# Rescheduling of the hand-over from the first attention's tail to the second attention's first batch, across Pool, ScalarE, VectorE and TensorE

A Trainium2 kernel in raw Bass, reviewed for correctness before it was run.

## The reference

~~~python
import numpy as np
import jax
import jax.numpy as jnp
def _softmax(x, axis=-1):
    return jax.nn.softmax(x, axis=axis)
def _gelu(x):
    return jax.nn.gelu(x, approximate=True)
def _silu(x):
    return jax.nn.silu(x)
def _sigmoid(x):
    return jax.nn.sigmoid(x)
def _layernorm(x, axis=-1, eps=1e-05):
    m = jnp.mean(x, axis=axis, keepdims=True)
    v = jnp.var(x, axis=axis, keepdims=True)
    return (x - m) / jnp.sqrt(v + eps)
def _scatter_add(tgt, idx, src, axis=0):
    return tgt.at[idx].add(src)
def _segment_sum(src, seg, n):
    return jax.ops.segment_sum(src, seg, n)
kernel_name = 'mk_adaln_ffn_d1_seqx_r8_3cc887'
def setup_inputs(seed: int=0):
    np.random.seed(seed)
    _w = jnp.asarray
    def _rec_inputs():
        import jax
        import jax.numpy as jnp
        _rk = jax.random.key(seed)
        x = -0.0002928 + 1 * jax.random.normal(jax.random.fold_in(_rk, 1), (4, 256, 128), jnp.float32)
        _lenS = 256 - jax.random.randint(jax.random.fold_in(_rk, 7), (4,), 0, max(1, 256 // 4) + 1, jnp.int32)
        _lenS2 = 256 - jax.random.randint(jax.random.fold_in(_rk, 8), (4,), 0, max(1, 256 // 4) + 1, jnp.int32)
        cond_64 = -0.0184271 + 1.00439 * jax.random.normal(jax.random.fold_in(_rk, 12), (4, 64), jnp.float32)
        _validS = jnp.arange(256)[None, :] < _lenS[:, None]
        _validS2 = jnp.arange(256)[None, :] < _lenS2[:, None]
        _causal = jnp.tril(jnp.ones((256, 256), dtype=bool))
        mask_BxS_bf1 = jnp.ones((4, 256), dtype=bool)
        return (x, cond_64, mask_BxS_bf1)
    x, cond_64, mask_BxS_bf1 = _rec_inputs()
    def _L0_cond_setup():
        import jax, jax.numpy as jnp
        import numpy as np
        DIM = 128
        HEADS = 16
        DIM_HEAD = 64
        SCALE = 8.0
        def ln(x, g, eps=1e-05):
            mean = x.mean(axis=-1, keepdims=True)
            var = ((x - mean) ** 2).mean(axis=-1, keepdims=True)
            return (x - mean) * jax.lax.rsqrt(var + eps) * g
        def l2norm(t):
            n = jnp.maximum(jnp.linalg.norm(t, axis=-1, keepdims=True), 1e-12)
            return t / n
        def rel_pos_bias(n, w0, b0, g0, w1, b1, g1, w2, b2, dtype):
            pos = jnp.arange(-n + 1, n, dtype=dtype)[:, None]
            h = jax.nn.silu(ln(pos @ w0 + b0, g0))
            h = jax.nn.silu(ln(h @ w1 + b1, g1))
            h = h @ w2 + b2
            i = jnp.arange(n)
            idx = i[:, None] - i[None, :] + n - 1
            bias = h[idx]
            return jnp.transpose(bias, (2, 0, 1))
        key = jax.random.key(seed)
        ks = jax.random.split(key, 16)
        b, n = (2, 256)
        inner = HEADS * DIM_HEAD
        s = 0.02
        return {'x': jax.random.normal(ks[0], (b, n, DIM), jnp.float32), 'mask': jnp.ones((b, n), dtype=bool), 'g_norm': jnp.ones((DIM,), jnp.float32), 'Wq': jax.random.normal(ks[1], (DIM, inner), jnp.float32) * s, 'Wkv': jax.random.normal(ks[2], (DIM, 2 * DIM_HEAD), jnp.float32) * s, 'q_scale': jnp.ones((DIM_HEAD,), jnp.float32), 'k_scale': jnp.ones((DIM_HEAD,), jnp.float32), 'null_kv': jax.random.normal(ks[3], (2, DIM_HEAD), jnp.float32), 'null_attn_bias': jax.random.normal(ks[4], (HEADS,), jnp.float32), 'w0': jax.random.normal(ks[5], (1, DIM), jnp.float32) * s, 'b0': jnp.zeros((DIM,), jnp.float32), 'g0': jnp.ones((DIM,), jnp.float32), 'w1': jax.random.normal(ks[6], (DIM, DIM), jnp.float32) * s, 'b1': jnp.zeros((DIM,), jnp.float32), 'g1': jnp.ones((DIM,), jnp.float32), 'w2': jax.random.normal(ks[7], (DIM, HEADS), jnp.float32) * s, 'b2': jnp.zeros((HEADS,), jnp.float32), 'Wout': jax.random.normal(ks[8], (inner, DIM), jnp.float32) * s, 'g_out': jnp.ones((DIM,), jnp.float32)}
    _L0_cond_all = _L0_cond_setup()
    _L0_cond_in = {k: v for k, v in _L0_cond_all.items() if k in ('g_norm', 'Wq', 'Wkv', 'q_scale', 'k_scale', 'null_attn_bias', 'w0', 'b0', 'g0', 'w1', 'b1', 'g1', 'w2', 'b2', 'Wout', 'g_out')}
    del _L0_cond_all
    def _L0_ffn_setup():
        import jax, jax.numpy as jnp
        import numpy as np
        DIM = 128
        HEADS = 16
        HD = DIM // HEADS
        M = 32
        E = 4
        K = 2
        HID = 256
        MID = 256
        LB = 0.01
        EPS = 1.1920929e-07
        def _rms(x, w):
            return x * jax.lax.rsqrt(jnp.mean(x * x, axis=-1, keepdims=True) + EPS) * w
        def _gelu(x):
            return jax.nn.gelu(x, approximate=False)
        key = jax.random.key(seed)
        ks = jax.random.split(key, 20)
        d = DIM
        w = lambda k, s: jax.random.normal(k, s, jnp.float32) * 0.02
        return {'x': jax.random.normal(ks[0], (4, 128, d), jnp.float32), 'n1_w': jnp.ones((d,), jnp.float32), 'n2_w': jnp.ones((d,), jnp.float32), 'wq': w(ks[1], (d, d)), 'wk': w(ks[2], (d, d)), 'wv': w(ks[3], (d, d)), 'wo': w(ks[4], (d, d)), 'qn_w': jnp.ones((HD,), jnp.float32), 'kn_w': jnp.ones((HD,), jnp.float32), 'gate_w': w(ks[5], (E, d)), 'e0_up': w(ks[6], (HID, d)), 'e0_down': w(ks[7], (d, HID)), 'e1_w1': w(ks[8], (HID, d)), 'e1_w2': w(ks[9], (HID, d)), 'e1_down': w(ks[10], (d, HID)), 'e2_l1': w(ks[11], (MID, d)), 'e2_l2': w(ks[12], (HID, MID)), 'e2_l3': w(ks[13], (MID, HID)), 'e2_l4': w(ks[14], (d, MID)), 'e3_down': w(ks[15], (d, d)), 'e3_up': w(ks[16], (HID, d)), 'e3_out': w(ks[17], (d, HID))}
    _L0_ffn_all = _L0_ffn_setup()
    _L0_ffn_in = {k: v for k, v in _L0_ffn_all.items() if k in ('n1_w', 'n2_w', 'wq', 'wk', 'wv', 'wo', 'qn_w', 'kn_w', 'gate_w', 'e0_up', 'e0_down', 'e1_w1', 'e1_w2', 'e1_down', 'e2_l1', 'e2_l2', 'e2_l3', 'e2_l4', 'e3_down', 'e3_up', 'e3_out')}
    del _L0_ffn_all
    return {'x': x, 'cond_64': cond_64, 'mask_BxS_bf1': mask_BxS_bf1, 'L0_cond_g_norm': _L0_cond_in['g_norm'], 'L0_cond_Wq': _L0_cond_in['Wq'], 'L0_cond_Wkv': _L0_cond_in['Wkv'], 'L0_cond_q_scale': _L0_cond_in['q_scale'], 'L0_cond_k_scale': _L0_cond_in['k_scale'], 'L0_cond_null_attn_bias': _L0_cond_in['null_attn_bias'], 'L0_cond_w0': _L0_cond_in['w0'], 'L0_cond_b0': _L0_cond_in['b0'], 'L0_cond_g0': _L0_cond_in['g0'], 'L0_cond_w1': _L0_cond_in['w1'], 'L0_cond_b1': _L0_cond_in['b1'], 'L0_cond_g1': _L0_cond_in['g1'], 'L0_cond_w2': _L0_cond_in['w2'], 'L0_cond_b2': _L0_cond_in['b2'], 'L0_cond_Wout': _L0_cond_in['Wout'], 'L0_cond_g_out': _L0_cond_in['g_out'], 'L0_ffn_n1_w': _L0_ffn_in['n1_w'], 'L0_ffn_n2_w': _L0_ffn_in['n2_w'], 'L0_ffn_wq': _L0_ffn_in['wq'], 'L0_ffn_wk': _L0_ffn_in['wk'], 'L0_ffn_wv': _L0_ffn_in['wv'], 'L0_ffn_wo': _L0_ffn_in['wo'], 'L0_ffn_qn_w': _L0_ffn_in['qn_w'], 'L0_ffn_kn_w': _L0_ffn_in['kn_w'], 'L0_ffn_gate_w': _L0_ffn_in['gate_w'], 'L0_ffn_e0_up': _L0_ffn_in['e0_up'], 'L0_ffn_e0_down': _L0_ffn_in['e0_down'], 'L0_ffn_e1_w1': _L0_ffn_in['e1_w1'], 'L0_ffn_e1_w2': _L0_ffn_in['e1_w2'], 'L0_ffn_e1_down': _L0_ffn_in['e1_down'], 'L0_ffn_e2_l1': _L0_ffn_in['e2_l1'], 'L0_ffn_e2_l2': _L0_ffn_in['e2_l2'], 'L0_ffn_e2_l3': _L0_ffn_in['e2_l3'], 'L0_ffn_e2_l4': _L0_ffn_in['e2_l4'], 'L0_ffn_e3_down': _L0_ffn_in['e3_down'], 'L0_ffn_e3_up': _L0_ffn_in['e3_up'], 'L0_ffn_e3_out': _L0_ffn_in['e3_out']}
def reference(x, cond_64, mask_BxS_bf1, L0_cond_g_norm, L0_cond_Wq, L0_cond_Wkv, L0_cond_q_scale, L0_cond_k_scale, L0_cond_null_attn_bias, L0_cond_w0, L0_cond_b0, L0_cond_g0, L0_cond_w1, L0_cond_b1, L0_cond_g1, L0_cond_w2, L0_cond_b2, L0_cond_Wout, L0_cond_g_out, L0_ffn_n1_w, L0_ffn_n2_w, L0_ffn_wq, L0_ffn_wk, L0_ffn_wv, L0_ffn_wo, L0_ffn_qn_w, L0_ffn_kn_w, L0_ffn_gate_w, L0_ffn_e0_up, L0_ffn_e0_down, L0_ffn_e1_w1, L0_ffn_e1_w2, L0_ffn_e1_down, L0_ffn_e2_l1, L0_ffn_e2_l2, L0_ffn_e2_l3, L0_ffn_e2_l4, L0_ffn_e3_down, L0_ffn_e3_up, L0_ffn_e3_out):
    import jax
    import jax.numpy as jnp
    def _L0_cond_ref(x, mask, g_norm, Wq, Wkv, q_scale, k_scale, null_kv, null_attn_bias, w0, b0, g0, w1, b1, g1, w2, b2, Wout, g_out):
        import jax, jax.numpy as jnp
        import numpy as np
        DIM = 128
        HEADS = 16
        DIM_HEAD = 64
        SCALE = 8.0
        def ln(x, g, eps=1e-05):
            mean = x.mean(axis=-1, keepdims=True)
            var = ((x - mean) ** 2).mean(axis=-1, keepdims=True)
            return (x - mean) * jax.lax.rsqrt(var + eps) * g
        def l2norm(t):
            n = jnp.maximum(jnp.linalg.norm(t, axis=-1, keepdims=True), 1e-12)
            return t / n
        def rel_pos_bias(n, w0, b0, g0, w1, b1, g1, w2, b2, dtype):
            pos = jnp.arange(-n + 1, n, dtype=dtype)[:, None]
            h = jax.nn.silu(ln(pos @ w0 + b0, g0))
            h = jax.nn.silu(ln(h @ w1 + b1, g1))
            h = h @ w2 + b2
            i = jnp.arange(n)
            idx = i[:, None] - i[None, :] + n - 1
            bias = h[idx]
            return jnp.transpose(bias, (2, 0, 1))
        b, n, _ = x.shape
        xn = ln(x, g_norm)
        q = (xn @ Wq).reshape(b, n, HEADS, DIM_HEAD).transpose(0, 2, 1, 3)
        kv = xn @ Wkv
        k, v = (kv[..., :DIM_HEAD], kv[..., DIM_HEAD:])
        nk = jnp.broadcast_to(null_kv[0], (b, 1, DIM_HEAD))
        nv = jnp.broadcast_to(null_kv[1], (b, 1, DIM_HEAD))
        k = jnp.concatenate([nk, k], axis=1)
        v = jnp.concatenate([nv, v], axis=1)
        q = l2norm(q) * q_scale
        k = l2norm(k) * k_scale
        sim = jnp.einsum('bhid,bjd->bhij', q, k) * SCALE
        bias = rel_pos_bias(n, w0, b0, g0, w1, b1, g1, w2, b2, q.dtype)
        null_bias = jnp.broadcast_to(null_attn_bias[:, None, None], (HEADS, n, 1))
        attn_bias = jnp.concatenate([null_bias, bias], axis=-1)
        sim = sim + attn_bias
        neg = -jnp.finfo(sim.dtype).max
        causal = jnp.triu(jnp.ones((n, n + 1), dtype=bool), k=2)
        sim = jnp.where(causal, neg, sim)
        m = jnp.pad(mask, ((0, 0), (1, 0)), constant_values=True)[:, None, None, :]
        sim = jnp.where(m, sim, neg)
        attn = jax.nn.softmax(sim, axis=-1)
        out = jnp.einsum('bhij,bjd->bhid', attn, v)
        out = out.transpose(0, 2, 1, 3).reshape(b, n, HEADS * DIM_HEAD)
        return ln(out @ Wout, g_out)
    def _L0_ffn_ref(x, n1_w, n2_w, wq, wk, wv, wo, qn_w, kn_w, gate_w, e0_up, e0_down, e1_w1, e1_w2, e1_down, e2_l1, e2_l2, e2_l3, e2_l4, e3_down, e3_up, e3_out):
        import jax, jax.numpy as jnp
        import numpy as np
        DIM = 128
        HEADS = 16
        HD = DIM // HEADS
        M = 32
        E = 4
        K = 2
        HID = 256
        MID = 256
        LB = 0.01
        EPS = 1.1920929e-07
        def _rms(x, w):
            return x * jax.lax.rsqrt(jnp.mean(x * x, axis=-1, keepdims=True) + EPS) * w
        def _gelu(x):
            return jax.nn.gelu(x, approximate=False)
        B, T, C = x.shape
        h = _rms(x, n1_w)
        heads = lambda w_: (h @ w_.T).reshape(B, T, HEADS, HD).transpose(0, 2, 1, 3)
        q = _rms(heads(wq), qn_w)
        k = _rms(heads(wk), kn_w)
        v = heads(wv)
        scores = jnp.einsum('bhqd,bhkd->bhqk', q, k) * HD ** (-0.5)
        causal = jnp.tril(jnp.ones((T, T), bool))
        scores = jnp.where(causal[None, None], scores, -jnp.inf)
        attn = jax.nn.softmax(scores, axis=-1)
        ao = jnp.einsum('bhqk,bhkd->bhqd', attn, v).transpose(0, 2, 1, 3).reshape(B, T, C) @ wo.T
        ao = ao.at[:, :, :M].set(0.0)
        x = x + ao
        xf = _rms(x, n2_w).reshape(-1, C)
        N = xf.shape[0]
        logits = jnp.nan_to_num(xf @ gate_w.T)
        probs = jax.nn.softmax(logits, axis=-1)
        topv, topi = jax.lax.top_k(probs, K)
        topv = topv / (topv.sum(-1, keepdims=True) + 1e-08)
        wts = jnp.zeros((N, E), x.dtype).at[jnp.arange(N)[:, None], topi].add(topv)
        o0 = _gelu(xf @ e0_up.T) @ e0_down.T
        o1 = jax.nn.silu(xf @ e1_w1.T) * (xf @ e1_w2.T) @ e1_down.T
        o2 = _gelu(_gelu(_gelu(xf @ e2_l1.T) @ e2_l2.T) @ e2_l3.T) @ e2_l4.T
        o3 = _gelu(_gelu(xf @ e3_down.T) @ e3_up.T) @ e3_out.T
        moe = wts[:, 0:1] * o0 + wts[:, 1:2] * o1 + wts[:, 2:3] * o2 + wts[:, 3:4] * o3
        moe = moe.reshape(B, T, C).at[:, :, :M].set(0.0)
        return x + moe
    x = x + _L0_ffn_ref(_L0_cond_ref(x, mask_BxS_bf1, L0_cond_g_norm, L0_cond_Wq, L0_cond_Wkv, L0_cond_q_scale, L0_cond_k_scale, cond_64, L0_cond_null_attn_bias, L0_cond_w0, L0_cond_b0, L0_cond_g0, L0_cond_w1, L0_cond_b1, L0_cond_g1, L0_cond_w2, L0_cond_b2, L0_cond_Wout, L0_cond_g_out), L0_ffn_n1_w, L0_ffn_n2_w, L0_ffn_wq, L0_ffn_wk, L0_ffn_wv, L0_ffn_wo, L0_ffn_qn_w, L0_ffn_kn_w, L0_ffn_gate_w, L0_ffn_e0_up, L0_ffn_e0_down, L0_ffn_e1_w1, L0_ffn_e1_w2, L0_ffn_e1_down, L0_ffn_e2_l1, L0_ffn_e2_l2, L0_ffn_e2_l3, L0_ffn_e2_l4, L0_ffn_e3_down, L0_ffn_e3_up, L0_ffn_e3_out)
    return x
_drawn_inputs = setup_inputs
def setup_inputs(seed=0):
    import zlib
    import numpy as np
    out = dict(_drawn_inputs(seed))
    spreads = {'L0_cond_g_norm': (1.0, 0.2),
     'L0_cond_q_scale': (1.0, 0.2),
     'L0_cond_k_scale': (1.0, 0.2),
     'L0_cond_b0': (0.0, 0.588),
     'L0_cond_g0': (1.0, 0.6),
     'L0_cond_b1': (0.0, 0.389),
     'L0_cond_g1': (1.0, 0.6),
     'L0_cond_b2': (0.0, 0.497),
     'L0_cond_g_out': (1.0, 0.2),
     'L0_ffn_n1_w': (1.0, 0.6),
     'L0_ffn_n2_w': (1.0, 0.6),
     'L0_ffn_qn_w': (1.0, 0.6),
     'L0_ffn_kn_w': (1.0, 0.6)}
    factors = {'L0_ffn_wq': 8.0,
     'L0_ffn_wk': 8.0,
     'L0_ffn_wo': 2.735,
     'L0_ffn_gate_w': 8.0,
     'L0_ffn_e0_up': 8.0,
     'L0_ffn_e0_down': 8.0,
     'L0_ffn_e1_w1': 8.0,
     'L0_ffn_e1_w2': 8.0,
     'L0_ffn_e1_down': 8.0,
     'L0_ffn_e2_l1': 8.0,
     'L0_ffn_e2_l2': 8.0,
     'L0_ffn_e2_l3': 8.0,
     'L0_ffn_e2_l4': 8.0,
     'L0_ffn_e3_down': 8.0,
     'L0_ffn_e3_up': 8.0,
     'L0_ffn_e3_out': 8.0}
    for name, (base, spread) in spreads.items():
        noise = np.random.default_rng([zlib.crc32(name.encode()), seed]).standard_normal(out[name].shape)
        drawn = base * np.exp(spread * noise) if base else spread * noise
        out[name] = jnp.asarray(drawn.astype(out[name].dtype))
    for name, factor in factors.items():
        out[name] = (out[name] * factor).astype(out[name].dtype)
    return out
~~~

## The kernel before

This version passed the check below.

Parts that the change does not touch are left out, as marked.

~~~python
from contextlib import ExitStack
import concourse.bass as bass
from concourse import mybir
F32 = mybir.dt.float32
BF16 = mybir.dt.bfloat16
U8 = mybir.dt.uint8
ALU = mybir.AluOpType
ACT = mybir.ActivationFunctionType
AX = mybir.AxisListType
P = 128
B, S, D = 4, 256, 128
T = S // P
H, DH = 16, 64
M = H // 2
HD = D // H
HID = 256
E = 4
SLOT = (0, 1, 0, 0, 1, 0)
PART_STEPS = 8
GROUPS = ((0, 2 * T, 0), (2 * T, T, 3072), (3 * T, T, 3072))
OFF = 32
DN = D - OFF
KEYS = S + 1
GT = 3 * P
EPS = 1.1920929e-07
FAR = 1e30
ROOM = 60.0
C_GN, C_N1, C_N2, C_QS, C_KS, C_NK, C_QN, C_KN = range(8)
R_GO, R_W0, R_B0, R_G0, R_B1, R_G1 = (D * i for i in range(6))
R_QS, R_KS, R_NV = (6 * D + DH * i for i in range(3))
R_QN, R_KN = 6 * D + 3 * DH, 6 * D + 3 * DH + HD
R_ALL = R_KN + HD
A_KK, A_V, A_W1, A_W2 = 0, P, P + DH, 2 * P + DH
A_Q = A_W2 + H
A_O = A_Q + H * DH
A_ALL = A_O + M * D
W_QKV = 0
W_O = W_QKV + 3 * D
W_G = W_O + DN
# ... lines 40 to 47 left out
W_DN = W_U3 + HID
W_ALL = W_DN + E * 2 * DN
def adaln_ffn(nc, x_d, cols_d, rows_d, small_d, mask_d, wa_d, wb_d, out_d):
    with ExitStack() as ctx:
        def sb(name, shape, dt=F32):
            return ctx.enter_context(nc.sbuf_tensor(name, shape, dt))
        def ps(name, shape):
            return ctx.enter_context(nc.psum_tensor(name, shape, F32))
        def sem(name):
            return ctx.enter_context(nc.semaphore(name))
        table_d = nc.dram_tensor("bias_table", (H, GT), F32, kind="Internal").ap()
        qinv_d = nc.dram_tensor("q_inverse_norms", (B, P, S), F32, kind="Internal").ap()
        null_d = nc.dram_tensor("null_weights", (H, S), F32, kind="Internal").ap()
        zinv_d = nc.dram_tensor("softmax_inverse_sums", (B, P, S), F32, kind="Internal").ap()
# ... lines 62 to 181 left out
        names = """ld_x ld_cols ld_rows ld_small ld_mask ld_wa ld_wb
# ... lines 183 to 188 left out
            kf_ready vf_ready ocm_ready qk_chunk qk_x exp_done px_exp px_ready mult_done pv_done z_done o_evac
            zmax_done zinv_ready zinv_stored zinv_spread on_ready y_done y_parts y_stat y_var y_rstd y_norm x2_done
            r_stat r_var r_rstd h2_ready h2_turned hT2_ready qkv_done raw_ready sq2_ready s64_ready r64_ready qkn_ready
            v2_done sq_x_ready p3_dve
            v2f_ready operands_zeroed part_done parts_ready parts_turned operands2_ready qk2_chunk exp2_done pv2_done o2_evac o2_turned ao_ready ao_turned
            aoT_ready wo_done x3_done p4_dve
# ... lines 195 to 213 left out
        def _(sp):
# ... lines 215 to 221 left out
            def spread_queries(b):
                sp.wait_ge(s["qinv_ready"], b + 1)
                sp.dma_start(qinv_d[b], qin[:, b]).then_inc(s["qinv_stored"], 16)
                sp.wait_ge(s["qinv_stored"], 16 * (b + 1))
                if not isinstance(b, int):
                    sp.wait_ge(s["q_done"], b)
                for g in range(2):
# ... lines 229 to 264 left out
        def _(pool):
# ... lines 266 to 283 left out
            pool.affine_select(out=tri[:], in_=tri[:], compare_op=ALU.is_ge, fill=0.0, base=-1,
                               pattern=[[1, E], [-1, E]], channel_multiplier=0).then_inc(s["consts"], 1)
            def rstd(var, eps, ve_, out, ready, done, count, base):
                pool.wait_ge(ready, base + 1)
                pool.tensor_tensor(ve_, var, eps[:, 0:var.shape[1]], ALU.add).then_inc(count, 1)
                pool.wait_ge(count, base + 1)
                pool.tensor_tensor(out, ve_, minus_half[:, 0:var.shape[1]], ALU.pow).then_inc(done, 1)
            pool.wait_ge(s["consts"], 1)
            rstd(mv_x[:, :, 1], ln_eps, ve_x[:], rs_x[:], s["x_stat"], s["x_rstd"], s["x_var"], 0)
            rstd(bmv[:, :, 1], ln_eps, bve[:], brs[:], s["bias_var"], s["bias_rstd"], s["bias_pool"], 0)
            for buf in (vn, px, table, ebx, zeros, keo, v2f):
                pool.memset(buf[:], 0.0)
            pool.tensor_copy(ident_bf[:], ident[:])
            pool.tensor_copy(later_bf[:], later[:]).then_inc(s["cleared"], 1)
            rstd(bmv[:, :, 1], ln_eps, bve[:], brs[:], s["bias_var"], s["bias_rstd"], s["bias_pool"], 1)
            def queries(b):
                pool.wait_ge(s["qinv_spread"], 64 * (b + 1))
                pool.tensor_tensor(qt[:, b], qt[:, b], spread[:], ALU.mult).then_inc(s["q_done"], 1)
            def operands(b):
                pool.wait_ge(s["keo_done"], 2 * (b + 1))
                pool.wait_ge(s["vn_done"], T)
                pool.wait_ge(s["mask_ready"], 1)
                pool.wait_ge(s["qk_chunk"], 6 * b)
                pool.wait_ge(s["qk_x"], b)
                pool.tensor_copy(kf[:], keo[:, b]).then_inc(s["kf_ready"], 1)
                pool.wait_ge(s["z_done"], 2 * b)
                pool.tensor_copy(vf[:], vn[:, b])
                pool.tensor_tensor(ocm[:], sum_rows[:, None, :, :].to_broadcast([P, 3, 4, 32]),
                                   mask[:, b, :, None, None].to_broadcast([P, 3, 4, 32]), ALU.mult).then_inc(s["vf_ready"], 1)
            def normalised(b):
                pool.wait_ge(s["zinv_spread"], 64 * (b + 1))
                pool.wait_ge(s["o_evac"], 2 * (b + 1))
                pool.wait_ge(s["y_done"], b)
                pool.tensor_tensor(on[:], o_raw[:], spread[:], ALU.mult).then_inc(s["on_ready"], 1)
                rstd(mv[:, :, 1], ln_eps, ve[:], rs[:], s["y_stat"], s["y_rstd"], s["y_var"], b)
            pool.memset(parts[:], 0.0)
            queries(0)
            operands(0)
            with pool.Fori(1, B - 1) as b:
                queries(b)
            operands(1)
            queries(B - 1)
            normalised(0)
            operands(2)
            normalised(1)
            def group_rstd(i):
                n = GROUPS[i][1]
                rstd(sum_sq[:, 0:n], rms_eps, ve_rms[:, 0:n], rs_rms[:, 0:n], s["r_stat"], s["r_rstd"], s["r_var"], i)
            def values2_in_place(b):
                pool.wait_ge(s["pv2_done"], 2 * b)
                pool.tensor_copy(v2f[:, :, :, 0:HD], v2[:, b]).then_inc(s["v2f_ready"], 1)
            operands(B - 1)
            group_rstd(0)
            pool.wait_ge(s["qk_chunk"], 6 * (B - 1))
            pool.memset(qt[:, 1], 0.0).then_inc(s["operands_zeroed"], 1)
            normalised(B - 2)
            group_rstd(1)
            pool.wait_ge(s["v2_done"], 1)
            values2_in_place(0)
            normalised(B - 1)
            group_rstd(2)
            pool.wait_ge(s["v2_done"], 3)
            with pool.Fori(1, B) as b:
                values2_in_place(b)
            for h in range(2):
                rstd(sum_sq[:], rms_eps, ve_rms[:], rs_rms[:], s["f_stat"], s["f_rstd"], s["f_var"], h)
                pool.wait_ge(s["x3_done"], 2 * (h + 1))
                pool.tensor_tensor(quarter(x, h), quarter(x, h), quarter(x2, h), ALU.add).then_inc(s["xs_ready"], 1)
        @block.scalar
        def _(act):
            nc_ = nc.scalar
            def bias_tanh(layer):
                act.wait_ge(s["bias_tanh_in"], layer + 1)
                nc_.activation(ht, hb, ACT.Tanh, scale=0.5).then_inc(s["bias_tanh"], 1)
            def bias_table():
                act.wait_ge(s["bias_top"], 1)
                nc_.activation(table[:, P - 1:P - 1 + S], mb[0:H, S:2 * S], ACT.Exp, bias=top[:, 3:4]).then_inc(s["table_ready"], 1)
                nc_.activation(null_row[:], zeros[0:H, :], ACT.Exp, bias=top[:, 0:1]).then_inc(s["null_ready"], 1)
            def norms(b):
                def queries(g):
                    act.wait_ge(s["q_proj"], 2 * b + g + 1)
                    nc_.activation(qsq[:, 4 * g:4 * g + 4], halves(sc[:, 1024 * g:1024 * (g + 1)], 4), ACT.Square).then_inc(s["qsq_ready"], 1)
                    nc_.copy(qt[:, b, 4 * g:4 * g + 4], halves(sc[:, 1024 * g:1024 * (g + 1)], 4)).then_inc(s["q_raw"], 1)
                queries(0)
                act.wait_ge(s["k_proj"], b + 1)
                nc_.activation(ksq[:, 0:P - 1], oa[:, 0:P - 1], ACT.Square)
                nc_.activation(ksq[:, P:KEYS], oa[:, P:KEYS], ACT.Square).then_inc(s["ksq_ready"], 1)
                act.wait_ge(s["keo_done"], 2 * b)
                nc_.copy(kr[:, 0:P - 1], oa[:, 0:P - 1])
                nc_.copy(kr[:, P:KEYS], oa[:, P:KEYS]).then_inc(s["kr_ready"], 1)
                queries(1)
                if isinstance(b, int):
                    bias_table()
                    nc_.preload_act_table(ACT.Sqrt)
# ... lines 378 to 391 left out
            nc_.preload_act_table(ACT.Exp)
            def group_read(i):
                first, n, at = GROUPS[i]
                act.wait_ge(s["qkv_done"], i + 1)
                group = halves(banks[:, at:at + 512 * n], n)
                nc_.copy(raw_of(qk_raw, i), group[:, :, 0:2 * D]).then_inc(s["raw_ready"], 1)
                nc_.copy(v2[:, first // T:(first + n) // T].rearrange("p b t h d -> p (b t) (h d)"), group[:, :, 2 * D:3 * D]).then_inc(s["v2_done"], 1)
                act.wait_ge(s["raw_ready"], i + 1)
                nc_.activation(raw_of(sq2, i), raw_of(qk_raw, i), ACT.Square).then_inc(s["sq2_ready"], 1)
            def group_roots(i):
# ... lines 402 to 404 left out
                nc_.preload_act_table(ACT.Exp)
            def exps(b, last=False):
                def chunk(c):
                    act.wait_ge(s["qk_chunk"], 6 * b + c + 1)
                    if not (isinstance(b, int) and b == 0):
                        act.wait_ge(s["z_done"], 2 * b - 1 + c // 3)
                    nc_.activation(pb[c], sc[:, 1024 * (c % 2):1024 * (c % 2 + 1)], ACT.Exp,
# ... lines 412 to 414 left out
                    act.wait_ge(s["on_ready"], b)
                    nc_.copy(o_raw[:, 4 * g:4 * g + 4], halves(oa, 4)).then_inc(s["o_evac"], 1)
                chunk(0)
                chunk(1)
                act.wait_ge(s["qk_x"], b + 1)
                nc_.activation(px[0:2], mb[0:2, 0:32].rearrange("p (e m q) -> p e m q", e=2, m=M), ACT.Exp,
                               bias=shift1[0:2, 3:4]).then_inc(s["px_exp"], 1)
                chunk(2)
                chunk(3)
                chunk(4)
                evacuate(0)
                chunk(5)
                if last:
                    group_read(0)
                    group_roots(0)
                evacuate(1)
            exps(0)
            with act.Fori(1, B - 1) as b:
                exps(b)
            exps(B - 1, True)
            def chunk2(b, c):
                act.wait_ge(s["qk2_chunk"], 6 * b + c + 1)
                if not (isinstance(b, int) and b == 0):
                    act.wait_ge(s["pv2_done"], 2 * b - 1 + c // 3)
                nc_.activation(pb[c], sc[:, 1024 * SLOT[c]:1024 * (SLOT[c] + 1)], ACT.Exp, bias=shift2[:, 3:4]).then_inc(s["exp2_done"], 1)
            def evacuate2(b, g):
                act.wait_ge(s["pv2_done"], 2 * b + g + 1)
                act.wait_ge(s["o2_turned"], b)
                nc_.copy(o2s[:, g], oa[:, 512 * g:512 * (g + 1)]).then_inc(s["o2_evac"], 1)
            def turned(b):
                act.wait_ge(s["ao_turned"], b + 1)
                nc_.copy(aoT[:], tm[:, 0:S]).then_inc(s["aoT_ready"], 1)
            def second_group(b, group=None):
                chunk2(b, 3)
                if group:
                    group_read(group)
                chunk2(b, 4)
                evacuate2(b, 0)
                chunk2(b, 5)
                evacuate2(b, 1)
                if group:
                    group_roots(group)
            for c in range(3):
                chunk2(0, c)
            second_group(0, 1)
            group_read(2)
            group_roots(2)
            with act.Fori(1, B) as b:
                for c in range(3):
                    chunk2(b, c)
                turned(b - 1)
                second_group(b)
            def unit(b, n, out, func=ACT.Gelu, scale=1.0, width=512):
                act.wait_ge(s["u_done"], 8 * b + n + 1)
                src = sc[:, 512 * (n % 4):512 * (n % 4) + width]
                nc_.activation(out, src if width < 512 else halves(src, 2), func, scale=scale).then_inc(s["u_act"], 1)
            def first_units(b):
                unit(b, 0, h2a)
                unit(b, 1, h3a, width=S)
                act.wait_ge(s["down_done"], 2 * b)
                unit(b, 2, h0)
                unit(b, 3, h2b)
            def last_units(b):
                unit(b, 4, th1, ACT.Tanh, 0.5)
                unit(b, 6, h3b)
                unit(b, 7, h2c)
            nc_.preload_act_table(ACT.Gelu)
            first_units(0)
            turned(B - 1)
            last_units(0)
            act.wait_ge(s["gates"], 7)
            nc_.activation(ga[2][:], lg[:], ACT.Exp).then_inc(s["gate_exp"], 1)
            nc_.preload_act_table(ACT.Gelu)
            with act.Fori(1, B) as b:
# ... lines 489 to 491 left out
        def _(dve):
# ... lines 493 to 628 left out
            def group_gain(i):
                n = GROUPS[i][1]
                dve.wait_ge(s["h2_turned"], i + 1)
                v.tensor_scalar(hT2[:, 0:D * n], (zb if i else mb)[:, 0:D * n], cols[:, C_N1:C_N1 + 1], D ** 0.5, ALU.mult, ALU.mult).then_inc(s["hT2_ready"], 1)
            def group_head_sums(i):
                n = GROUPS[i][1]
# ... lines 635 to 638 left out
            def group_normalised(i):
# ... lines 640 to 648 left out
                dve.wait_ge(s["qkn_ready"], i + 1)
            def weigh(b, tail, last=False):
                def chunk(c):
                    g, k = divmod(c, 3)
                    dve.wait_ge(s["exp_done"], 6 * b + c + 1)
                    if k < 2:
                        p, w = pb[c].rearrange("p (e m i) -> p e m i", e=2, m=2), eb0[:, :, 4 * g + 2 * k:4 * g + 2 * k + 2]
                    else:
                        p, w = pb[c].rearrange("p (e m i) -> p e m i", e=2, m=4), eb1[:, :, 4 * g:4 * g + 4]
                    v.tensor_tensor(p, p, w, ALU.mult).then_inc(s["mult_done"], 1)
# ... lines 659 to 674 left out
                if last:
                    group_normalised(0)
                    split(0)
                elif tail:
                    norm_y(b - 1)
                dve.wait_ge(s["z_done"], 2 * b + 2)
                v.tensor_scalar(zmx[:], zb[:, 0:S], 1e-37, None, ALU.max).then_inc(s["zmax_done"], 1)
                dve.wait_ge(s["zmax_done"], b + 1)
                dve.wait_ge(s["zinv_stored"], 16 * b)
                v.reciprocal(zin[:], zmx[:]).then_inc(s["zinv_ready"], 1)
            def norm_y(b):
                dve.wait_ge(s["y_done"], b + 1)
                for t in range(T):
# ... lines 688 to 695 left out
                for t in range(T):
                    last = v.tensor_scalar(yn[:, t], mb[:, S + D * t:S + D * (t + 1)], mv[:, t, 0:1], rs[:, t:t + 1], ALU.subtract, ALU.mult)
                last.then_inc(s["y_norm"], 1)
                dve.wait_ge(s["y_norm"], b + 1)
                v.tensor_tensor(tiles(x2, b), yn[:], row(R_GO)[:, None, :].to_broadcast([P, T, D]), ALU.mult).then_inc(s["x2_done"], 1)
            v.memset(v2f[:, :, :, HD:HD + 1], 1.0).then_inc(s["p4_dve"], 1)
            def split(b):
# ... lines 703 to 727 left out
                part(v.tensor_tensor(pq[:, :, 4], rest[:, 1], pq[:, :, 3], ALU.subtract))
                after(k2)
                v.tensor_tensor(pk[:, :, 0], rest[:, 2], pk[:, :, 1], ALU.subtract).then_inc(s["parts_ready"], 1)
                assert n[0] == PART_STEPS
            weigh(0, False)
            with dve.Fori(1, B - 1) as b:
                weigh(b, True)
            weigh(B - 1, True, True)
            def operands_out(b, g):
                dve.wait_ge(s["parts_turned"], 2 * b + g + 1)
                v.tensor_copy(qT2[:, 4 * g:4 * g + 4], halves(turned_bf[:, 0:1024], 4))
                for e in range(2):
                    r = slice(DH * e, DH * (e + 1))
                    last = v.tensor_copy(kT2[r, e, 4 * g:4 * g + 4], halves(turned_bf[r, 1024:2048], 4))
                last.then_inc(s["operands2_ready"], 1)
            def weighted_outputs(b):
                dve.wait_ge(s["o2_turned"], b + 1)
                view = tm.rearrange("p (n r k) -> p n r k", n=2 * 4, r=4)
                v.reciprocal(rz2[:], view[:, :, :, HD:HD + 1]).then_inc(s["p4_dve"], 1)
                dve.wait_ge(s["p4_dve"], b + 2)
                v.tensor_tensor(ao[:].rearrange("p t (g r d) -> p (t g) r d", g=4, r=4), view[:, :, :, 0:HD],
                                rz2[:].to_broadcast([P, 2 * 4, 4, HD]), ALU.mult).then_inc(s["ao_ready"], 1)
            def add_attention(b):
                dve.wait_ge(s["wo_done"], b + 1)
                v.tensor_tensor(tiles(x2, b)[:, :, OFF:D], tiles(x2, b)[:, :, OFF:D],
                                halves(tm[:, 512:512 + T * DN], T), ALU.add).then_inc(s["x3_done"], 1)
            dve.wait_ge(s["operands_zeroed"], 1)
            operands_out(0, 0)
            operands_out(0, 1)
            split(1)
            norm_y(B - 2)
            group_sums(1)
            operands_out(1, 0)
            group_scaled(1)
            group_gain(1)
            norm_y(B - 1)
            group_sums(2)
            operands_out(1, 1)
            group_scaled(2)
            group_head_sums(1)
            group_gain(2)
            group_normalised(1)
            split(2)
            group_head_sums(2)
            group_normalised(2)
            for b in range(1, B - 1):
                weighted_outputs(b - 1)
                operands_out(b + 1, 0)
                add_attention(b - 1)
                operands_out(b + 1, 1)
                if b + 2 < B:
                    split(b + 2)
            weighted_outputs(B - 2)
            add_attention(B - 2)
            def gate_inputs(h, turned, logits):
                dve.wait_ge(s["x3_done"], 2 * h + 2)
                square_sums(4 * h, 4, s["f_stat"])
                dve.wait_ge(s["f_rstd"], h + 1)
                over_rms(4 * h, 4, s["f_ready"])
                dve.wait_ge(s["f_turned"], h + 1)
                v.tensor_scalar(xfT[:, 2 * h:2 * h + 2], halves(turned, 2), cols[:, C_N2:C_N2 + 1], D ** 0.5, ALU.mult, ALU.mult).then_inc(s["xfT_ready"], 1)
                dve.wait_ge(s["gate_done"], h + 1)
                v.tensor_copy(quarter(lg, h), halves(logits, 4)).then_inc(s["lg_ready"], 1)
            def silu_expert(b):
                dve.wait_ge(s["u_act"], 7 * b + 5)
                v.scalar_tensor_tensor(si1, th1, 1.0, halves(sc[:, 0:512], 2), ALU.add, ALU.mult).then_inc(s["silu_a"], 1)
                dve.wait_ge(s["silu_a"], b + 1)
                dve.wait_ge(s["u_done"], 8 * b + 6)
                dve.wait_ge(s["down_done"], 2 * b)
                v.tensor_tensor(h1, si1, halves(sc[:, 512:1024], 2), ALU.mult).then_inc(s["h1_ready"], 1)
# ... lines 798 to 807 left out
            NT = B * T
# ... lines 809 to 851 left out
        def _(pe):
# ... lines 853 to 858 left out
            def values_of(h):
                pe.wait_ge(s["xb_ready"], h + 1)
                wv = wa[:, A_V:A_V + DH]
                for i in range(T):
                    xkb, at = xk[:, T * h + i], 512 * h + 3 * DH * i
                    mm(oa[:, at:at + DH], xkb[:, 0:P], wv, start=True, stop=False)
                    mm(oa[:, at:at + DH], last_row[:], rows[0:1, R_NV:R_NV + DH], start=False, stop=True)
                    mm(oa[:, at + DH:at + 2 * DH], xkb[:, P:2 * P], wv, start=True, stop=True)
                    last = mm(oa[0:2, at + 2 * DH:at + 3 * DH], xkb[:, S - 1:KEYS], wv, start=True, stop=True)
# ... lines 868 to 883 left out
            def project(b):
                def queries(g):
                    if not (isinstance(b, int) and b == 0):
                        pe.wait_ge(s["q_raw"], 2 * b - 1 + g)
                    for m in range(4 * g, 4 * g + 4):
# ... lines 889 to 913 left out
            def scores(b, c):
                g, k = divmod(c, 3)
                if not (isinstance(b, int) and 6 * b + c < 2):
                    pe.wait_ge(s["exp_done"], 6 * b + c - 1)
                for e in range(2):
                    if k < 2:
                        m0 = 4 * g + 2 * k
                        lhs, rhs = kf[:, e, 0:P], qt[:, b, m0:m0 + 2]
                    else:
                        lhs, rhs = kf[:, e, P:2 * P], qt[:, b, 4 * g:4 * g + 4, P:S]
                    out = sc[:, 1024 * (c % 2) + 512 * e:1024 * (c % 2) + 512 * (e + 1)]
                    last = mm(out.rearrange("p (m i) -> p m i", m=rhs.shape[1]), lhs, rhs, start=True, stop=True)
                last.then_inc(s["qk_chunk"], 1)
            def extra_scores(b):
                if not (isinstance(b, int) and b < 2):
                    pe.wait_ge(s["y_norm"], b - 1)
                for e in range(2):
                    last = mm(mb[0:2, 16 * e:16 * (e + 1)].rearrange("p (m q) -> p m q", q=2), kf[:, e, S - 1:KEYS],
                              qt[:, b, :, P - 1:S:P], start=True, stop=True)
                last.then_inc(s["qk_x"], 1)
            def values(b, g):
# ... lines 935 to 939 left out
                for k in range(2):
                    for part in range(3):
                        for e in range(2):
# ... lines 943 to 945 left out
                                rhs = pb[3 * g + k][:, 512 * e:512 * (e + 1)]
                            elif part == 1:
                                out, rhs = by_pair[:, :, P:S], late[:, e, 2 * k:2 * k + 2]
                            else:
                                out, rhs = by_pair[:, :, P - 1:S:P], px[:, e, 4 * g + 2 * k:4 * g + 2 * k + 2]
                            last = mm(out, vf[:, part], rhs, start=(part == 0), stop=(part == 2))
                last.then_inc(s["pv_done"], 1)
            def sums(b, g):
                if g == 0:
                    pe.wait_ge(s["zmax_done"], b)
                late = pb[3 * g + 2].rearrange("p (e m i) -> p e m i", e=2, m=4)
                for e in range(2):
                    for part in range(3):
                        for r in range(4):
                            out = zb[32 * r:32 * (r + 1), 0:S]
                            if part == 0:
                                rhs = pb[3 * g + r // 2][:, 512 * e + S * (r % 2):512 * e + S * (r % 2 + 1)]
                            elif part == 1:
                                out, rhs = out[:, P:S], late[:, e, r]
                            else:
                                out, rhs = out[:, P - 1:S:P], px[:, e, 4 * g + r]
                            last = mm(out, ocm[:, part, 2 * g + e], rhs, start=(g == 0 and e == 0 and part == 0),
                                      stop=(g == 1 and e == 1 and part == 2), skip_group_check=True)
                last.then_inc(s["z_done"], 1)
            def out_product(b):
                pe.wait_ge(s["on_ready"], b + 1)
                for t in range(T):
                    for m in range(M):
                        last = mm(mb[:, S + D * t:S + D * (t + 1)], on[:, m, P * t:P * (t + 1)],
                                  wa[:, A_O + D * m:A_O + D * (m + 1)], start=(m == 0), stop=(m == M - 1))
                last.then_inc(s["y_done"], 1)
            def turn2(i):
                first, n, _ = GROUPS[i]
                pe.wait_ge(s["h2_ready"], i + 1)
                for t in range(n):
                    last = turn((zb if i else mb)[:, D * t:D * (t + 1)], xc[:, first + t], ident[:])
                last.then_inc(s["h2_turned"], 1)
            def project2(i):
                _, n, at = GROUPS[i]
                pe.wait_ge(s["hT2_ready"], i + 1)
                for t in range(n):
                    last = mm(banks[:, at + 512 * t:at + 512 * t + 3 * D], hT2[:, P * t:P * (t + 1)], wb[:, W_QKV:W_QKV + 3 * D], start=True, stop=True)
                last.then_inc(s["qkv_done"], 1)
            def attend(b, tail, last=False):
                pe.wait_ge(s["q_done"], b + 1)
                pe.wait_ge(s["kf_ready"], b + 1)
                scores(b, 0)
                scores(b, 1)
                extra_scores(b)
                scores(b, 2)
                scores(b, 3)
                scores(b, 4)
                if last:
                    pe.wait_ge(s["px_exp"], b + 1)
                    turn2(0)
                values(b, 0)
                scores(b, 5)
                sums(b, 0)
                if last:
                    pe.wait_ge(s["ld_wb"], 16)
                    pe.wait_ge(s["exp_done"], 6 * b + 6)
                    project2(0)
                if tail:
                    out_product(b - 1)
                values(b, 1)
                sums(b, 1)
            pe.wait_ge(s["q_raw"], 2 * B)
            attend(0, False)
            with pe.Fori(1, B - 1) as b:
                attend(b, True)
            attend(B - 1, True, True)
            def turn_parts(b, g):
                pe.wait_ge(s["parts_ready"], b + 1)
                if not (isinstance(b, int) and b == 0):
                    pe.wait_ge(s["exp2_done"], 6 * b - 4 + 3 * g)
                elif g:
# ... lines 1022 to 1028 left out
                last.then_inc(s["parts_turned"], 1)
            def scores2(b, c, following=True):
                g, k = divmod(c, 3)
                start = isinstance(b, int) and b == 0
                if c == 0:
                    pe.wait_ge(s["operands2_ready"], 2 * b + 1)
                    if not start:
                        pe.wait_ge(s["exp2_done"], 6 * b)
                elif c == 1:
                    pe.wait_ge(s["operands2_ready"], 2 * b + 2)
                elif c == 4 and following:
                    pe.wait_ge(s["operands2_ready"], 2 * b + 3)
                else:
                    pe.wait_ge(s["exp2_done"], 6 * b + {2: 1, 3: 3, 4: 2, 5: 4}[c])
                at = 1024 * SLOT[c]
                n = 4 if k < 2 else 8
                wide = 1024 // n
                for i in range(n):
                    m, e = divmod(8 * g + (4 * k if k < 2 else 0) + i, 2)
                    if k < 2:
                        lhs, rhs = kT2[:, e, m, 0:P], qT2[:, m]
                    else:
                        lhs, rhs = kT2[:, e, m, P:S], qT2[:, m, P:S]
                    mm(sc[:, at + wide * i:at + wide * (i + 1)], lhs, rhs, start=(i % (n // 2) == 0), stop=False, skip_group_check=True)
                for j in range(2):
                    bank = halves(sc[:, at + 512 * j:at + 512 * (j + 1)], n // 2)
                    last = mm(bank[:, :, 0:P], ident_bf[:], later_bf[:, None, :].to_broadcast([P, n // 2, P]), start=False, stop=True,
                              skip_group_check=True)
                last.then_inc(s["qk2_chunk"], 1)
            def values2(b, g):
                pe.wait_ge(s["exp2_done"], 6 * b + 3 * g + 3)
                pe.wait_ge(s["v2f_ready"], b + 1)
                pe.wait_ge(s["p4_dve"], 1)
                if not (isinstance(b, int) and b == 0):
                    pe.wait_ge(s["o2_evac"], 2 * b - 1 + g)
                for k in range(2):
                    for part in range(2):
                        for r in range(4):
                            out = oa[32 * r:32 * (r + 1), 512 * g + S * k:512 * g + S * (k + 1)]
                            if part == 0:
                                rhs = pb[3 * g + k][:, S * r:S * (r + 1)]
                            else:
                                out, rhs = out[:, P:S], pb[3 * g + 2][:, P * (4 * k + r):P * (4 * k + r + 1)]
                            last = mm(out, v2f[:, part, 8 * g + 4 * k + r], rhs, start=(k == 0 and part == 0), stop=(part == 1),
                                      skip_group_check=True)
                last.then_inc(s["pv2_done"], 1)
            def turn_outputs(b):
                pe.wait_ge(s["v2_done"], 3)
                pe.wait_ge(s["o2_evac"], 2 * (b + 1))
                if not (isinstance(b, int) and b == 0):
                    pe.wait_ge(s["x3_done"], b)
                for t in range(T):
                    for k in range(4):
                        last = turn(tm[:, 512 * t + P * k:512 * t + P * (k + 1)], o2s[:, k // 2, S * (k % 2) + P * t:S * (k % 2) + P * (t + 1)], ident[:])
                last.then_inc(s["o2_turned"], 1)
            def turn_back(b):
                pe.wait_ge(s["ao_ready"], b + 1)
                for t in range(T):
                    last = turn(tm[:, P * t:P * (t + 1)], ao[:, t], ident[:])
                last.then_inc(s["ao_turned"], 1)
            def out_product2(b):
                pe.wait_ge(s["aoT_ready"], b + 1)
                for t in range(T):
                    last = mm(tm[:, 512 + DN * t:512 + DN * (t + 1)], aoT[:, P * t:P * (t + 1)], wb[:, W_O:W_O + DN], start=True, stop=True)
                last.then_inc(s["wo_done"], 1)
            def attend2(b, tail, following):
                scores2(b, 0)
                scores2(b, 1)
                if tail:
                    turn_outputs(b - 1)
                scores2(b, 2)
                if following:
                    turn_parts(b + 1, 0)
                if tail:
                    turn_back(b - 1)
                scores2(b, 3)
                if not tail:
                    turn2(1)
                values2(b, 0)
                if not tail:
                    project2(1)
                scores2(b, 4, following)
                if tail:
                    out_product2(b - 1)
                else:
                    pe.wait_ge(s["v2_done"], 2)
                    out_product(B - 1)
                scores2(b, 5)
                if following:
                    turn_parts(b + 1, 1)
                values2(b, 1)
            pe.wait_ge(s["v2_done"], 1)
            turn_parts(0, 0)
            turn_parts(0, 1)
            attend2(0, False, True)
            turn2(2)
            project2(2)
            with pe.Fori(1, B - 1) as b:
                attend2(b, True, True)
            attend2(B - 1, True, False)
            def gate(h, turned, logits):
                pe.wait_ge(s["f_ready"], h + 1)
                for t in range(4):
                    last = turn(turned[:, D * t:D * (t + 1)], xc[:, 4 * h + t], ident[:])
                last.then_inc(s["f_turned"], 1)
                pe.wait_ge(s["xfT_ready"], h + 1)
                for t in range(4):
                    last = mm(logits[:, E * t:E * (t + 1)], xfT[:, 2 * h + t // 2, P * (t % 2):P * (t % 2 + 1)], wb[:, W_G:W_G + E],
                              start=True, stop=True)
                last.then_inc(s["gate_done"], 1)
            def layer(n, w, src, outs=2):
                chunks = len(src)
                for o in range(outs):
                    for i, part in enumerate(src):
                        last = mm(sc[:, 512 * (n % 4) + S * o:512 * (n % 4) + S * (o + 1)],
                                  wb[:, w + HID * i + P * o:w + HID * i + P * (o + 1)], part, start=(i == 0), stop=(i == chunks - 1))
                last.then_inc(s["u_done"], 1)
            def first_layers(b):
                xin = [xfT[:, b]]
                pe.wait_ge(s["silu_a"], b)
                layer(0, W_L1, xin)
                pe.wait_ge(s["h1_ready"], b)
                layer(1, W_D3, xin, 1)
                pe.wait_ge(s["u_act"], 7 * b)
                layer(2, W_E0, xin)
                pe.wait_ge(s["u_act"], 7 * b + 1)
                layer(3, W_L2, [h2a[:, 0], h2a[:, 1]])
            def last_layers(b):
                xin = [xfT[:, b]]
                layer(4, W_E11, xin)
                pe.wait_ge(s["u_act"], 7 * b + 2)
# ... lines 1160 to 1191 left out
def kernel(**a):
# ... lines 1193 to 1201 left out
    cols = np.stack([c["g_norm"], f["n1_w"], f["n2_w"], np.tile(c["q_scale"], 2), np.tile(c["k_scale"], 2),
                     np.tile(cond[0], 2), np.tile(f["qn_w"], H), np.tile(f["kn_w"], H)], axis=1)
# ... lines 1204 to 1220 left out
    arrays = {f"in_{k}": np.ascontiguousarray(v) for k, v in arrays.items()}
    nc = bacc.Bacc("TRN2", target_bir_lowering=False, num_devices=1)
    ins = [nc.dram_tensor(k, v.shape, mybir.dt.from_np(v.dtype), kind="ExternalInput").ap() for k, v in arrays.items()]
    out = nc.dram_tensor("out", (B * S, D), F32, kind="ExternalOutput").ap()
# ... lines 1225 to 1228 left out
~~~

## The change

The change brings the last output product of the first attention forward, so that its layer norm no longer waits behind the projection of the second token group. Pool applies the last softmax normalisation before it places the second attention's values, and the reciprocal-root step for `y` becomes its own function, `rstd_of_y`. TensorE gets a dedicated `first_attend2` order for batch 0, in which group 1's turn and projection come after the output product and group 2's follow at the end. New waits on `v2_done` and `y_norm` guard the two PSUM banks that these steps share.

~~~diff
--- before.py
+++ after.py
@@ -314,8 +314,9 @@
                 pool.wait_ge(s["zinv_spread"], 64 * (b + 1))
                 pool.wait_ge(s["o_evac"], 2 * (b + 1))
                 pool.wait_ge(s["y_done"], b)
                 pool.tensor_tensor(on[:], o_raw[:], spread[:], ALU.mult).then_inc(s["on_ready"], 1)
+            def rstd_of_y(b):
                 rstd(mv[:, :, 1], ln_eps, ve[:], rs[:], s["y_stat"], s["y_rstd"], s["y_var"], b)
             pool.memset(parts[:], 0.0)
             queries(0)
             operands(0)
@@ -323,10 +324,12 @@
                 queries(b)
             operands(1)
             queries(B - 1)
             normalised(0)
+            rstd_of_y(0)
             operands(2)
             normalised(1)
+            rstd_of_y(1)
             def group_rstd(i):
                 n = GROUPS[i][1]
                 rstd(sum_sq[:, 0:n], rms_eps, ve_rms[:, 0:n], rs_rms[:, 0:n], s["r_stat"], s["r_rstd"], s["r_var"], i)
             def values2_in_place(b):
@@ -336,12 +339,14 @@
             group_rstd(0)
             pool.wait_ge(s["qk_chunk"], 6 * (B - 1))
             pool.memset(qt[:, 1], 0.0).then_inc(s["operands_zeroed"], 1)
             normalised(B - 2)
+            rstd_of_y(B - 2)
             group_rstd(1)
+            normalised(B - 1)
             pool.wait_ge(s["v2_done"], 1)
             values2_in_place(0)
-            normalised(B - 1)
+            rstd_of_y(B - 1)
             group_rstd(2)
             pool.wait_ge(s["v2_done"], 3)
             with pool.Fori(1, B) as b:
                 values2_in_place(b)
@@ -445,13 +450,13 @@
                 act.wait_ge(s["ao_turned"], b + 1)
                 nc_.copy(aoT[:], tm[:, 0:S]).then_inc(s["aoT_ready"], 1)
             def second_group(b, group=None):
                 chunk2(b, 3)
-                if group:
-                    group_read(group)
                 chunk2(b, 4)
                 evacuate2(b, 0)
                 chunk2(b, 5)
+                if group:
+                    group_read(group)
                 evacuate2(b, 1)
                 if group:
                     group_roots(group)
             for c in range(3):
@@ -758,10 +763,10 @@
             norm_y(B - 2)
             group_sums(1)
             operands_out(1, 0)
             group_scaled(1)
+            norm_y(B - 1)
             group_gain(1)
-            norm_y(B - 1)
             group_sums(2)
             operands_out(1, 1)
             group_scaled(2)
             group_head_sums(1)
@@ -976,13 +981,17 @@
                 last.then_inc(s["y_done"], 1)
             def turn2(i):
                 first, n, _ = GROUPS[i]
                 pe.wait_ge(s["h2_ready"], i + 1)
+                if i:
+                    pe.wait_ge(s["v2_done"], i)
                 for t in range(n):
                     last = turn((zb if i else mb)[:, D * t:D * (t + 1)], xc[:, first + t], ident[:])
                 last.then_inc(s["h2_turned"], 1)
             def project2(i):
                 _, n, at = GROUPS[i]
+                if i:
+                    pe.wait_ge(s["y_norm"], B)
                 pe.wait_ge(s["hT2_ready"], i + 1)
                 for t in range(n):
                     last = mm(banks[:, at + 512 * t:at + 512 * t + 3 * D], hT2[:, P * t:P * (t + 1)], wb[:, W_QKV:W_QKV + 3 * D], start=True, stop=True)
                 last.then_inc(s["qkv_done"], 1)
@@ -1090,8 +1099,11 @@
                 pe.wait_ge(s["aoT_ready"], b + 1)
                 for t in range(T):
                     last = mm(tm[:, 512 + DN * t:512 + DN * (t + 1)], aoT[:, P * t:P * (t + 1)], wb[:, W_O:W_O + DN], start=True, stop=True)
                 last.then_inc(s["wo_done"], 1)
+            def last_out_product():
+                pe.wait_ge(s["y_norm"], B - 1)
+                out_product(B - 1)
             def attend2(b, tail, following):
                 scores2(b, 0)
                 scores2(b, 1)
                 if tail:
@@ -1101,29 +1113,36 @@
                     turn_parts(b + 1, 0)
                 if tail:
                     turn_back(b - 1)
                 scores2(b, 3)
-                if not tail:
-                    turn2(1)
                 values2(b, 0)
-                if not tail:
-                    project2(1)
                 scores2(b, 4, following)
                 if tail:
                     out_product2(b - 1)
-                else:
-                    pe.wait_ge(s["v2_done"], 2)
-                    out_product(B - 1)
                 scores2(b, 5)
                 if following:
                     turn_parts(b + 1, 1)
                 values2(b, 1)
+            def first_attend2():
+                scores2(0, 0)
+                scores2(0, 1)
+                scores2(0, 2)
+                turn_parts(1, 0)
+                scores2(0, 3)
+                values2(0, 0)
+                last_out_product()
+                scores2(0, 4)
+                turn2(1)
+                scores2(0, 5)
+                turn_parts(1, 1)
+                project2(1)
+                values2(0, 1)
+                turn2(2)
+                project2(2)
             pe.wait_ge(s["v2_done"], 1)
             turn_parts(0, 0)
             turn_parts(0, 1)
-            attend2(0, False, True)
-            turn2(2)
-            project2(2)
+            first_attend2()
             with pe.Fori(1, B - 1) as b:
                 attend2(b, True, True)
             attend2(B - 1, True, False)
             def gate(h, turned, logits):
~~~

## The check

The check is the build for the chip, then a run in the instruction-level simulator with its race detector on. The run must end, and the outputs must be finite and agree with the reference within bounds. The ways it can end:

A. it passes
B. a data race: two accesses to the same memory (SBUF, PSUM or DRAM) that nothing orders, a PSUM bank conflict among them
C. a semaphore race: a wait that different increments can meet, or an increment or clear that is not ordered with a wait and can change what the wait sees
D. deadlock or hang: instructions wait on each other for ever, whether the build finds the cycle, the simulator stops, or the run times out
E. NaN or inf turns up in an output or on the way
F. wrong values: finite, but they differ from the reference by more than the check allows
G. a read of memory that was never written or still holds another tile's data, or an access out of bounds
H. the build refuses the kernel: no space, an operand or instruction that the hardware rules do not allow, or a check of the builder such as low-precision accumulation
I. the chip stops the program with an error

## The review, before the run

Taking `B = 4`, the batch-0 streams after the change are as follows.

- **PE:** `scores2(0,0..2)`, `turn_parts(1,0)`, `scores2(0,3)`, `values2(0,0)`, `out_product(3)`, `scores2(0,4)`, `turn2(1)`, `scores2(0,5)`, `turn_parts(1,1)`, `project2(1)`, `values2(0,1)`, `turn2(2)`, `project2(2)`.
- **DVE:** `split(1)`, `norm_y(2)`, `group_sums(1)`, `operands_out(1,0)`, `group_scaled(1)`, `norm_y(3)`, `group_gain(1)`, `group_sums(2)`, `operands_out(1,1)`, `group_scaled(2)`, `group_head_sums(1)`, `group_gain(2)`.
- **Pool:** `normalised(2)`, `rstd_of_y(2)`, `group_rstd(1)`, `normalised(3)`, `values2_in_place(0)`, `rstd_of_y(3)`, `group_rstd(2)`.
- **ACT:** chunks 0 to 4, `evacuate2(0,0)`, chunk 5, `group_read(1)`, `evacuate2(0,1)`, `group_roots(1)`, `group_read(2)`.

**Place of least trust: the `mb`/`zb` banks (columns 3072 to 4095, inferred from `tm` and `GROUPS`).** Five uses now follow one another.
- `out_product(3)` overwrites y of batch 2 in `mb[:, S:2S]`. `pe.wait_ge(s["y_norm"], B - 1)` covers the last read of it.
- `turn2(1)` writes `zb`. The last zmax read precedes `h2_ready` 2 on DVE, which has itself waited on `zmax_done`. `norm_y(3)` may read `mb` meanwhile, but that is the other bank.
- `project2(1)` writes both banks. `y_norm >= 4` covers the y read, and `hT2_ready >= 2` covers `group_gain(1)` reading `zb`.
- `turn2(2)` overwrites `zb`. `v2_done >= 2` is signalled by the second ACT copy in `group_read(1)`, after the raw copy on the same engine. The unchanged `turn_outputs` relies on the same kind of order.
- `project2(2)` waits for `hT2_ready` 3, after `group_gain(2)` has read `zb`. The `mb` read of group 1 is already covered by `v2_done` 2.

**Deadlock.**
- `values2(0,0)` needs `v2f_ready` 1, which now sits behind `normalised(3)` on Pool. That needs `zinv_spread` 256, `o_evac` 8 and `y_done` 3, all from the first attention.
- `group_rstd(1)` ahead of it needs `r_stat` 2. That comes from DVE after `norm_y(2)`, whose `y_rstd` 3 Pool has already given.
- `out_product(3)` needs `on_ready` 4, given before `values2_in_place(0)`.
- `norm_y(3)` needs `y_done` 4, then `y_rstd` 4. Pool reaches `rstd_of_y(3)` with no further PE step.
- `scores2(0,4)` needs `operands2_ready` 3, which DVE gives before `norm_y(3)`. `turn2(1)` needs `h2_ready` 2, also given before `norm_y(3)`.
- `project2(1)` needs `hT2_ready` 2, which follows `turn2(1)`. ACT reaches `group_read(1)` after `qk2_chunk` 6 and `pv2_done` 1, both earlier on PE.
- `evacuate2(0,1)` needs `pv2_done` 2 from `values2(0,1)`, which does not wait on ACT past chunk 5.
- `group_head_sums(1)` needs the squares of `group_read(1)`. `turn2(2)` needs `v2_done` 2 and `h2_ready` 3. No cycle appears.

**Score slots.** Slot 1 goes chunk 1, `turn_parts(1,0)` at `exp2_done` 2, chunk 4 at `operands2_ready` 3, then `turn_parts(1,1)` at `exp2_done` 5. Slot 0 goes chunk 2, chunk 3 at 3, chunk 5 at 4. `operands_out(1,g)` overwrites `qT2` and `kT2` halves only after `turn_parts(1,g)`, which follows the scores that read them.

**`hT2`.** `group_gain(2)` follows `turn2(2)`, which follows `v2_done` 2, so `project2(1)` has finished reading.

**Other SBUF.**
- `on` is rewritten only after `y_done` 3.
- `sum_sq` and `rs_rms` are reused after `group_scaled(1)`.
- `mv` and `rs` keep their stat and rstd handshake.
- ACT's `evacuate2(0,0)` now precedes `group_read(1)`. It still follows `operands_out(1,0)`, and now also `normalised(3)`, through `qk2_chunk` 5.
- The raw and square buffers are written no earlier than before. Hidden aliasing of scratch buffers is the remaining uncertainty.

**Counts.** Each `normalised` call has one matching `rstd_of_y`, so `y_rstd` ends at 4. `qk2_chunk`, `pv2_done`, `parts_turned`, `h2_turned` and `qkv_done` receive the same totals. `attend2` is now called only with `tail` true. Each newly waited semaphore is incremented by one engine only.

**Numerics and build.** The arithmetic, shapes and dtypes are unchanged. `norm_y(3)` still precedes `group_sums(2)`.

Chances: A 0.90, B 0.04, C 0.01, D 0.03, E 0.003, F 0.01, G 0.003, H 0.002, I 0.002.

Forecast: A.

## The result

The version passed the check.

## An earlier try

An earlier version of this change deadlocked:

~~~text
DeadlockException: Deadlock detected!
simulate(): machine quiescent with 51 timeline(s) still parked — deadlock:
  core 0 I-1086: parked on SemWait { wait: SyncWait { sync_type: semaphore, id: 199, ant_name: Some("parts_turned"), wait_mode: sem_ge_imm, wait_value: Some(4), wait_reg: None }, receive_overhead_ns: 7 }
  core 0 I-1087: parked on DeviceAcquire { device: Engine { engine: DVE, component: WAIT_STAGE }, role: OTHER, parts: DeviceParts { mask: 65535, mode: 0 } }
  core 0 I-1088: parked on DeviceAcquire { device: Engine { engine: DVE, component: WAIT_STAGE }, role: OTHER, parts: DeviceParts { mask: 65535, mode: 0 } }
  core 0 I-1090: parked on DeviceAcquire { device: Engine { engine: DVE, component: WAIT_STAGE }, role: OTHER, parts: DeviceParts { mask: 65535, mode: 0 } }
  core 0 I-1092: parked on DeviceAcquire { device: Engine { engine: DVE, component: WAIT_STAGE }, role: OTHER, parts: DeviceParts { mask: 65535, mode: 0 } }
  core 0 I-1094: parked on DeviceAcquire { device: Engine { engine: DVE, component: WAIT_STAGE }, role: OTHER, parts: DeviceParts { mask: 65535, mode: 0 } }
[cut]
~~~

From that version to this one:

~~~diff
--- before.py
+++ after.py
@@ -445,23 +445,23 @@
             def evacuate2(b, g):
                 act.wait_ge(s["pv2_done"], 2 * b + g + 1)
                 act.wait_ge(s["o2_turned"], b)
                 nc_.copy(o2s[:, g], oa[:, 512 * g:512 * (g + 1)]).then_inc(s["o2_evac"], 1)
             def turned(b):
                 act.wait_ge(s["ao_turned"], b + 1)
                 nc_.copy(aoT[:], tm[:, 0:S]).then_inc(s["aoT_ready"], 1)
             def second_group(b, group=None):
                 chunk2(b, 3)
-                if group:
-                    group_read(group)
                 chunk2(b, 4)
                 evacuate2(b, 0)
                 chunk2(b, 5)
+                if group:
+                    group_read(group)
                 evacuate2(b, 1)
                 if group:
                     group_roots(group)
             for c in range(3):
                 chunk2(0, c)
             second_group(0, 1)
             group_read(2)
             group_roots(2)
             with act.Fori(1, B) as b:
@@ -976,26 +976,27 @@
                 pe.wait_ge(s["on_ready"], b + 1)
                 for t in range(T):
                     for m in range(M):
                         last = mm(mb[:, S + D * t:S + D * (t + 1)], on[:, m, P * t:P * (t + 1)],
                                   wa[:, A_O + D * m:A_O + D * (m + 1)], start=(m == 0), stop=(m == M - 1))
                 last.then_inc(s["y_done"], 1)
             def turn2(i):
                 first, n, _ = GROUPS[i]
                 pe.wait_ge(s["h2_ready"], i + 1)
+                if i:
+                    pe.wait_ge(s["v2_done"], i)
                 for t in range(n):
                     last = turn((zb if i else mb)[:, D * t:D * (t + 1)], xc[:, first + t], ident[:])
                 last.then_inc(s["h2_turned"], 1)
             def project2(i):
                 _, n, at = GROUPS[i]
                 if i:
                     pe.wait_ge(s["y_norm"], B)
-                    pe.wait_ge(s["v2_done"], i)
                 pe.wait_ge(s["hT2_ready"], i + 1)
                 for t in range(n):
                     last = mm(banks[:, at + 512 * t:at + 512 * t + 3 * D], hT2[:, P * t:P * (t + 1)], wb[:, W_QKV:W_QKV + 3 * D], start=True, stop=True)
                 last.then_inc(s["qkv_done"], 1)
             def attend(b, tail, last=False):
                 pe.wait_ge(s["q_done"], b + 1)
                 pe.wait_ge(s["kf_ready"], b + 1)
                 scores(b, 0)
                 scores(b, 1)
~~~

## Which parts matter

Each of these was run through the same check:

- the change without its part at lines 980 to 985 (from `for t in range(n):`) of the kernel before: failed with a data race ("PsumBankConflict: PSUM bank conflict (core 0): PE WRITE(banks) and the earlier Activation READ(banks) both use PSUM bank 6, partitions 0-31, and nothing orders them: the earlier instruction is Activation instruction #95 and engine PE is only synchronized with Activation instructions through #93. Two engines may not access one 2048-byte PSUM bank within the same 32-partition quadrant at the same time, reads included and whether or not their bytes overlap (here partitions 0-127 on Activation and 0-127 on PE): the bank is one single-ported RAM per partition")
- the change without its part at lines 1113 to 1125 (from `else:`) of the kernel before: deadlocked ("DeadlockException: Deadlock detected! / simulate(): machine quiescent with 15 timeline(s) still parked — deadlock: /   core 0 I-1068: parked on SemWait { wait: SyncWait { sync_type: semaphore, id: 173, ant_name: Some("y_done"), wait_mode: sem_ge_imm, wait_value: Some(4), wait_reg: None }, receive_overhead_ns: 7 }")

## Why

The change moves the last `out_product(B - 1)` ahead of group 1's projection. It holds because the streams of Pool, ACT, DVE and PE were all moved to match, and because a deleted wait got a new place.

**ACT's read of group 1 against PE's projection.** In the new PE order, `turn_parts(1, 1)` stands before `project2(1)`. It waits on `exp2_done` at 6·1 − 4 + 3 = 5, which is `chunk2(0, 4)`.
- In the earlier try ACT still ran `group_read(1)` before that chunk, waiting for `qkv_done` 2 from `project2(1)`. PE waited for ACT's fifth chunk, which stood behind a wait for PE's later projection.
- The report fits: a DVE instruction is parked on `parts_turned` 4, which is 2·1 + 1 + 1, the wait in `operands_out(1, 1)`.
- In this version `group_read(group)` comes after `chunk2(b, 5)`, so no chunk that PE waits for before `project2(1)` stands behind that read. `evacuate2(0, 1)` needs only `values2(0, 1)`, which waits for no ACT step past chunk 5.

**The shared PSUM banks at column 3072.** The old `pe.wait_ge(s["v2_done"], 2)` before `out_product(B - 1)` did two jobs. It guarded that product, and it also kept the later `turn2(2)` off a bank that ACT was still reading for group 1. The product now runs before the projection, so only the second job remains.
- `pe.wait_ge(s["v2_done"], i)` in `turn2` does it. It asks for 2 before `turn2(2)`, and `v2_done` rises with the second copy of `group_read(1)`.
- With the part holding this wait and the `y_norm` wait left out, the check stopped on bank 6: a PE write against an ACT read that nothing ordered.
- Reading that pair as `turn2(2)` against `group_read(1)` is an inference. It fits because `turn2(2)` otherwise waits only for `h2_ready` 3, and nothing printed on the way to that waits for a copy of `group_read(1)`. It also suggests that `zb` is bank 6.
- The earlier try had the `v2_done` wait in `project2`, one call too late for `turn2(2)`. It deadlocked before this could show.

**The `y` region.** `project2(1)` overwrites the bank where `norm_y(3)` reads. On DVE, `norm_y(B - 1)` now precedes `group_gain(1)` and itself waits for `y_norm` 4, so `hT2_ready` 2 already implies that wait. The written `pe.wait_ge(s["y_norm"], B)` states the order openly. Removing it alone was not run.
In the same way `y_norm` 3 in `last_out_product` is implied through `r_stat`, `group_rstd(1)` and `on_ready` 4, if `r_stat` rises in `group_sums(1)`. Also not run.

**DVE order against PE order.** DVE now needs `y_done` 4 before it gives `hT2_ready` 2, so `out_product(3)` must precede `project2(1)` on PE.
- With the part at lines 1113 to 1125 left out, `out_product(3)` sits behind a wait for `v2_done` 2, while the other parts have removed `project2(1)` from `attend2`. The report shows `y_done` 4 never reached.
- Had the old `project2(1)` call stayed, it would have waited for `hT2_ready` 2 behind that same product. This was not run.

**Pool.** `values2(0, 0)` precedes `out_product(3)` on PE and needs `v2f_ready` 1. On Pool, `normalised(B - 1)` now precedes `values2_in_place(0)`, and of `y_done` it needs only 3. The root step for batch 3 needs `y_stat` 4, hence `y_done` 4. Had it stayed inside `normalised`, it would have stood before `values2_in_place(0)` and closed a cycle. Splitting out `rstd_of_y` and placing its last call after `values2_in_place(0)` avoids this. That slip was not run.

The two runs remove whole parts, so they do not show each wait to be needed by itself. Whether the new order is faster is not shown.

## On a chip

The simulator pass does not show how the chip's `Exp`, `Tanh`, `Gelu` and `Sqrt` results compare: the Trainium skill's page "ScalarE: Activation LUTs" describes them as table fits and measures `exp` off by up to 165 ULP and `sqrt` by up to 58 over inputs in [1,2). How closely the simulator follows those tables rests on nothing shown, and no chip run or timing is printed.

## The review in hindsight

The forecast was right. The deciding step was writing out all four streams and then checking the waits between them, in particular "ACT reaches `group_read(1)` after `qk2_chunk` 6 and `pv2_done` 1, both earlier on PE". The earlier try failed over exactly this point, with `group_read` before the fifth chunk. The choice of the `mb`/`zb` banks as least trusted, with `v2_done >= 2` guarding `turn2(2)`, matches the bank 6 conflict of the run without that part.

Two links were left implicit. The review lists "`turn_parts(1,1)` at `exp2_done` 5" under score slots but does not tie it to ACT's order, where it is the link that closes the earlier try's cycle. It also credits `y_norm >= 4` with covering the `y` read, without noting that `hT2_ready` 2 already implies it from the DVE order. Neither affects the conclusion.

## What to carry to other kernels

When a step is moved on one in-order engine, write out every engine's stream again and check that no engine waits for a result that stands behind its own overdue signal; here ACT's read had to move past the chunk that PE needed first. When a wait is dropped because the access that it stood beside has moved, look for later accesses that it also protected, and put it before the first of them. In PSUM, ask this per bank and quadrant, reads included: the wait one call too late, on the projection instead of the transpose, does not protect the bank.
